# Moving the relation one-hot from the Vector engine to GpSimd, and taking gather offsets straight from the resident source-index table

A Trainium2 kernel in raw Bass, reviewed for correctness before it was run.

## The reference

~~~python
import numpy as np
import jax
import jax.numpy as jnp
def _softmax(x, axis=-1):
    return jax.nn.softmax(x, axis=axis)
def _gelu(x):
    return jax.nn.gelu(x, approximate=True)
def _silu(x):
    return jax.nn.silu(x)
def _sigmoid(x):
    return jax.nn.sigmoid(x)
def _layernorm(x, axis=-1, eps=1e-05):
    m = jnp.mean(x, axis=axis, keepdims=True)
    v = jnp.var(x, axis=axis, keepdims=True)
    return (x - m) / jnp.sqrt(v + eps)
def _scatter_add(tgt, idx, src, axis=0):
    return tgt.at[idx].add(src)
def _segment_sum(src, seg, n):
    return jax.ops.segment_sum(src, seg, n)
kernel_name = 'mk_gnn_preln_d1_gnn_r32_480b9d'
def setup_inputs(seed: int=0):
    np.random.seed(seed)
    _w = jnp.asarray
    def _rec_inputs():
        import jax
        import jax.numpy as jnp
        _gk = jax.random.key(seed)
        x = -0.000202 + 1 * jax.random.normal(jax.random.fold_in(_gk, 1), (50000, 128), jnp.float32)
        src = jax.random.randint(jax.random.fold_in(_gk, 2), (50000,), 0, 50000, jnp.int32)
        dst = jax.random.randint(jax.random.fold_in(_gk, 3), (50000,), 0, 50000, jnp.int32)
        _o = jnp.argsort(dst, stable=True)
        src = src[_o]
        dst = dst[_o]
        edge_type_32 = jax.random.randint(jax.random.fold_in(_gk, 12), (50000,), 0, 32, jnp.int32)
        edge_weight1 = jax.random.uniform(jax.random.fold_in(_gk, 13), (50000, 1), jnp.float32, 0.0, 0.999998)
        return (x, src, dst, edge_type_32, edge_weight1)
    x, src, dst, edge_type_32, edge_weight1 = _rec_inputs()
    def _L0_gnn_setup():
        import jax, jax.numpy as jnp
        import numpy as np
        N, E, D, F, R, B = (50000, 50000, 128, 128, 32, 8)
        key = jax.random.key(seed)
        ks = jax.random.split(key, 9)
        h = jax.random.normal(ks[0], (N, D), dtype=jnp.float32)
        src = jax.random.randint(ks[1], (E,), 0, N, dtype=jnp.int32)
        dst = jax.random.randint(ks[2], (E,), 0, N, dtype=jnp.int32)
        etype = jax.random.randint(ks[3], (E,), 0, R, dtype=jnp.int32)
        norm = jax.random.uniform(ks[4], (E, 1), dtype=jnp.float32)
        weight = jax.random.normal(ks[5], (B, D, F), dtype=jnp.float32) * (2.0 / (D + F)) ** 0.5
        w_comp = jax.random.normal(ks[6], (R, B), dtype=jnp.float32) * (2.0 / (R + B)) ** 0.5
        loop_weight = jax.random.normal(ks[7], (D, F), dtype=jnp.float32) * (2.0 / (D + F)) ** 0.5
        h_bias = jnp.zeros((F,), dtype=jnp.float32)
        return {'h': h, 'src': src, 'dst': dst, 'etype': etype, 'norm': norm, 'weight': weight, 'w_comp': w_comp, 'loop_weight': loop_weight, 'h_bias': h_bias}
    _L0_gnn_all = _L0_gnn_setup()
    _L0_gnn_in = {k: v for k, v in _L0_gnn_all.items() if k in ('weight', 'w_comp', 'loop_weight', 'h_bias')}
    del _L0_gnn_all
    return {'x': x, 'src': src, 'dst': dst, 'edge_type_32': edge_type_32, 'edge_weight1': edge_weight1, 'L0_gnn_weight': _L0_gnn_in['weight'], 'L0_gnn_w_comp': _L0_gnn_in['w_comp'], 'L0_gnn_loop_weight': _L0_gnn_in['loop_weight'], 'L0_gnn_h_bias': _L0_gnn_in['h_bias']}
def reference(x, src, dst, edge_type_32, edge_weight1, L0_gnn_weight, L0_gnn_w_comp, L0_gnn_loop_weight, L0_gnn_h_bias):
    import jax
    import jax.numpy as jnp
    def _L0_gnn_ref(h, src, dst, etype, norm, weight, w_comp, loop_weight, h_bias):
        import jax, jax.numpy as jnp
        import numpy as np
        N, E, D, F, R, B = (50000, 50000, 128, 128, 32, 8)
        n_nodes, d_in = h.shape
        n_rels = w_comp.shape[0]
        W_rel = jnp.einsum('rb,bdf->rdf', w_comp, weight)
        seg = etype * n_nodes + dst
        agg = jax.ops.segment_sum(h[src] * norm, seg, num_segments=n_rels * n_nodes)
        agg = agg.reshape(n_rels, n_nodes, d_in)
        node_repr = jnp.einsum('rnd,rdf->nf', agg, W_rel)
        node_repr = node_repr + h_bias + h @ loop_weight
        return jax.nn.relu(node_repr)
    h = jnp.maximum(_layernorm(x, axis=-1), 0.0)
    x = x + _L0_gnn_ref(h, src, dst, edge_type_32, edge_weight1, L0_gnn_weight, L0_gnn_w_comp, L0_gnn_loop_weight, L0_gnn_h_bias)
    return x
_drawn_inputs = setup_inputs
def setup_inputs(seed=0):
    import zlib
    import numpy as np
    out = dict(_drawn_inputs(seed))
    spreads = {'L0_gnn_h_bias': (0.0, 0.1)}
    factors = {}
    for name, (base, spread) in spreads.items():
        noise = np.random.default_rng([zlib.crc32(name.encode()), seed]).standard_normal(out[name].shape)
        drawn = base * np.exp(spread * noise) if base else spread * noise
        out[name] = jnp.asarray(drawn.astype(out[name].dtype))
    for name, factor in factors.items():
        out[name] = (out[name] * factor).astype(out[name].dtype)
    return out
~~~

## The kernel before

This version passed the check below.

Parts that the change does not touch are left out, as marked.

~~~python
from contextlib import ExitStack
import numpy as np
import concourse.bass as bass
from concourse import mybir
ALU = mybir.AluOpType
ACT = mybir.ActivationFunctionType
F32 = mybir.dt.float32
BF16 = mybir.dt.bfloat16
F16 = mybir.dt.float16
I32 = mybir.dt.int32
AX_X = mybir.AxisListType.X
P = 128
G = 4
RING = 3
TYPES = 7
EPS = 1e-5
CHUNKS = 2
DV = 2
NRING = 4
LRING = 8
SEG_P = 96
EARLY = 4
PICKED = 3
PREP = 7
PREP_STEPS = 14
PICK_STEP = PREP + EARLY * PREP_STEPS
SEG_STEP = 44
MODE_STORE = 40
SPAN = 8
ROW_STEPS = 8
ROW_EVERY = 4
# ... lines 32 to 40 left out
def beyond(g, n):
    return isinstance(g, int) and g >= n
def is_before(g, n):
    return isinstance(g, int) and g < n
def tiles_of(edges):
    return -(-edges // (P * G)) * G
def pad_node(nodes):
    return -(-nodes // P) * P
def build_layer(nc, x, src, dst_cols, dst, dst_next, type_rows, norm, weight, mix_weight, loop_weight, bias, out):
    N, D = x.shape
    NT = src.shape[1]
    NG = NT // G
    EP = NT * P
    B = weight.shape[0]
    R = mix_weight.shape[0] // G
    F = loop_weight.shape[1]
    NW = -(-N // P)
    LAST = N - (NW - 1) * P
    NGW = -(-NW // G)
    SEG = SEG_P * CHUNKS
    BINS = NGW * G + SPAN
    EARLY_ROWS = LRING * G * SEG
    DST_PAD = pad_node(N)
    NODE_ROWS = (NW + 1) * P
    DUMMY = EP + NODE_ROWS
    ROWS = DUMMY + P
    C = F + 1
    assert D == P and F == P and R * G == P and 2 * G * P <= 1024 and B == 8
    assert EARLY_ROWS <= 4 * RING * G * P and NG > PICK_STEP + 2 * G * PICKED
    assert DST_PAD == NW * P and BINS <= 511 and NG > RING and NGW > LRING and LRING % NRING == 0
    msgs = nc.dram_tensor("msgs", [ROWS, C], F32, kind="Internal").ap()
    mode = nc.dram_tensor("mode", [1, 1], I32, kind="Internal").ap()
    ctx = ExitStack()
    with ctx:
        def sb(name, shape, dt=F32):
            return ctx.enter_context(nc.sbuf_tensor(name, shape, dt))
        def psum(name, shape, dt=F32):
            return ctx.enter_context(nc.psum_tensor(name, shape, dt))
        def sem(name):
            return ctx.enter_context(nc.semaphore(name))
        iota_i = sb("iota_i", [P, P], I32)
        part_i = sb("part_i", [P, 1], I32)
        iota_n = sb("iota_n", [P, P])
        part_f = sb("part_f", [P, 1])
# ... lines 85 to 88 left out
        root = sb("root", [P, 1])
        win_i = sb("win_i", [P, BINS], I32)
        win_off = sb("win_off", [P, BINS])
        w_all = sb("w_all", [P, B, F])
        w_loop = sb("w_loop", [P, F])
        w_mix = sb("w_mix", [P, G * B])
        src_all = sb("src_all", [P, NT], I32)
        type_bc = sb("type_bc", [P, 2, TYPES, P], I32)
        kind_i = sb("kind_i", [P, 1], I32)
        kind_f = sb("kind_f", [P, 1])
        norm_all = sb("norm_all", [P, NT])
        dst_i = sb("dst_i", [P, NT], I32)
        dst_f = sb("dst_f", [P, NT])
        dst_c = sb("dst_c", [P, NT], I32)
        next_i = sb("next_i", [P, 1], I32)
        next_f = sb("next_f", [P, 1])
        first_bin = sb("first_bin", [P, 1], I32)
        first_binf = sb("first_binf", [P, 1])
        bins = sb("bins", [P, SPAN])
# ... lines 108 to 112 left out
        bin_count = sb("bin_count", [P, SPAN, BINS], F16)
        bad16 = sb("bad16", [P, 1], F16)
        ones16 = sb("ones16", [P, 1], F16)
        falls = sb("falls", [P, NT])
        bad = sb("bad", [P, 4])
        hist = sb("hist", [1, BINS + 1])
        ones_row = sb("ones_row", [1, BINS])
        upto = sb("upto", [1, BINS])
        start = sb("start", [1, BINS])
        start_c = sb("start_c", [1, BINS])
        node_row = sb("node_row", [1, BINS])
        big = sb("big", [1, BINS])
        row_tab = sb("row_tab", [1, BINS], I32)
        early_tab = sb("early_tab", [1, LRING * G], I32)
        mode_f = sb("mode_f", [1, 4])
        mode_i = sb("mode_i", [1, 1], I32)
        xg = sb("xg", [P, RING, G, D])
        stats = sb("stats", [P, RING, DV, 6])
        mv = sb("mv", [P, RING, DV, 2])
        squares = sb("squares", [P, RING, G - DV])
        neg_mean = sb("neg_mean", [P, RING, G])
        std = sb("std", [P, RING, G])
        h = sb("h", [P, RING, G, D])
        hT = sb("hT", [P, RING, G, P])
        idx = sb("idx", [P, RING, G], I32)
        hotT = sb("hotT", [P, RING, P])
        rstd = sb("rstd", [P, RING, G])
        gain = sb("gain", [P, RING, G])
        mix = sb("mix", [P, RING, G, B])
        z = sb("z", [P, RING, 3, F])
        u = sb("u", [P, RING, F])
        sum_a = sb("sum_a", [P, RING, F])
        sum_b = sb("sum_b", [P, RING, F])
        msg = sb("msg", [P, RING, G, C])
        xw = sb("xw", [P, LRING, G, D])
        nstats = sb("nstats", [P, NRING, G, 6])
        nmv = sb("nmv", [P, NRING, G, 2])
        nstd = sb("nstd", [P, NRING, G])
        nrstd = sb("nrstd", [P, NRING, G])
        shift = sb("shift", [P, NRING, G])
        hw = sb("hw", [P, NRING, G, D])
        hwT = sb("hwT", [P, NRING, G, P])
        seg = sb("seg", [P, LRING, G, CHUNKS, C])
        rel = sb("rel", [SEG_P, NRING, G, CHUNKS])
        pick = sb("pick", [P, NRING, G, CHUNKS, P])
        res = sb("res", [P, NRING, G, F])
        cz = sb("cz", [P, C])
        cm = sb("cm", [P, C])
        ccur = sb("ccur", [P, C])
# ... lines 162 to 164 left out
        cc = sb("cc", [P, 8])
        cidx = sb("cidx", [P, 1], I32)
        y_ps = [psum(f"y_ps{r}", [P, B, F]) for r in range(RING)]
        hT_ps = psum("hT_ps", [P, G, P])
        mix_ps = psum("mix_ps", [P, 512])
        free_first, free_next = (NT - 3) % RING, (NT - 2) % RING
        win_ps = [y_ps[free_first][:, 0:G, :], y_ps[free_first][:, G:2 * G, :],
                  y_ps[free_next][:, 0:G, :], y_ps[free_next][:, G:2 * G, :]]
        hwT_ps = [hT_ps[:, :, :], mix_ps[:, :].rearrange("p (t e) -> p t e", t=G)]
        s_iotas = sem("s_iotas")
        passed = {e: sem(f"passed_{e}") for e in ("sp", "pool", "dve")}
        s_step = sem("s_step")
        s_src = sem("s_src")
        s_types = [sem(f"s_types{q}") for q in range(2)]
        s_norm = sem("s_norm")
        s_dst = sem("s_dst")
        s_dst_c = sem("s_dst_c")
        s_consts = sem("s_consts")
        s_weights = sem("s_weights")
        s_loop = sem("s_loop")
        s_share = sem("s_share")
        s_floats = sem("s_floats")
        s_meta = sem("s_meta")
        s_limits = sem("s_limits")
        s_below = sem("s_below")
        s_bins = sem("s_bins")
        s_hist = sem("s_hist")
        s_start = sem("s_start")
        s_table = sem("s_table")
        s_idx = sem("s_idx")
        s_gather = [sem(f"s_gather{i}") for i in range(RING * G)]
        s_bn = sem("s_bn")
        s_mean = sem("s_mean")
        s_mean_act = sem("s_mean_act")
        s_squares = sem("s_squares")
        s_hot = sem("s_hot")
        s_std = sem("s_std")
        s_rstd = sem("s_rstd")
        s_gain = sem("s_gain")
        s_mix = sem("s_mix")
        s_relu = sem("s_relu")
        s_mix_ps = sem("s_mix_ps")
        s_hT = sem("s_hT")
        s_hT_sb = sem("s_hT_sb")
        s_y_high = sem("s_y_high")
        s_y = sem("s_y")
        s_z_high = sem("s_z_high")
        s_z = sem("s_z")
        s_u = sem("s_u")
        s_a = sem("s_a")
        s_b = sem("s_b")
        s_msg = sem("s_msg")
        s_dst_col = sem("s_dst_col")
        s_stored = [sem(f"s_stored{q}") for q in range(RING)]
# ... lines 219 to 248 left out
        X_WIN = x[0:(NW - 1) * P, :].rearrange("(w p) d -> p w d", p=P)
        OUT_WIN = out[0:(NW - 1) * P, :].rearrange("(w p) d -> p w d", p=P)
        LAST_FULL = NW - 1 - (NGW - 1) * G
        block = ctx.enter_context(nc.Block())
        @block.sync
        def _(sp):
            def load_types(c):
                if c >= 2:
                    sp.wait_ge(s_hot, (c - 1) * TYPES)
                groups = min(TYPES, NG - c * TYPES)
                for j in range(G):
                    sp.dma_start(type_bc[R * j:R * j + R, c % 2, 0:groups, :],
                                 type_rows[j:j + 1, c * TYPES:c * TYPES + groups, :].to_broadcast([R, groups, P])
                                 ).then_inc(s_types[c % 2], 16)
            sp.dma_start(src_all[:, :], src).then_inc(s_src, 16)
            load_types(0)
            sp.dma_start(norm_all[:, :], norm).then_inc(s_norm, 16)
            sp.dma_start(dst_c[:, :], dst_cols).then_inc(s_dst_c, 16)
            def store_messages(g, n, q):
                sp.wait_ge(s_msg, g * G + G)
                sp.wait_ge(s_dst_col, g + 1)
                sp.dma_start(msgs[g * G * P:(g + 1) * G * P, :].rearrange("(p t) c -> p (t c)", t=G),
                             msg[:, q, :, :].rearrange("p t c -> p (t c)")).then_inc(s_stored[q], 16)
                if g % TYPES == 0 and (g // TYPES + 1) * TYPES < NG:
                    load_types(g // TYPES + 1)
                if g == 1:
                    load_node_constants()
# ... lines 276 to 283 left out
            def load_windows(g, q, table, done, full=G, last=0):
                windows = full + (last > 0)
                _, rows = nc.values_load_multi_w_load_instructions(
                    table[0:1, bass.ds(g * G, windows)], (mybir.EngineType.SP,), min_val=0, max_val=ROWS - SEG,
                    skip_runtime_bounds_check_because="first_row is clamped to EP - SEG or counts compacted rows")
                for j, row in enumerate(rows):
                    sp.dma_start(seg[0:SEG_P, q, j, :, :].rearrange("p c f -> p (c f)"),
                                 msgs[bass.ds(row, SEG), :].rearrange("(p c) f -> p (c f)", c=CHUNKS)
                                 ).then_inc(done, 16)
            for g in range(NG):
# ... lines 294 to 307 left out
            with sp.If(compact > 0):
                with sp.Fori(0, NW + 2) as w:
                    sp.wait_ge(c_zero, w + 1)
                    hold(sp, passed["sp"])
                    sp.dma_start(msgs[bass.ds(w * P + EP, P), :], cz[:, :]).then_inc(c_zero_st, 16)
                with sp.Fori(0, NT) as t:
                    sp.dma_start(cm[:, :], msgs[bass.ds(t * P, P), :]).then_inc(c_load, 16)
                    sp.wait_ge(c_st, t * 16 + 16)
                    hold(sp, passed["sp"])
                sp.wait_ge(n_rel, EARLY)
                for q in range(LRING):
                    sp.wait_ge(n_seg[q], 16 * G)
                    load_windows(q, q, row_tab, c_reload)
            def reload_windows(g, n, q, full=G, last=0):
                sp.wait_ge(n_res, g - (LRING - 1))
                load_windows(g, q, row_tab, n_seg[q], full, last)
            sweep(sp, NGW - 1, reload_windows, LRING, LRING, LRING)
            g = NGW - 1
            reload_windows(g, g // LRING, g % LRING, LAST_FULL, LAST)
        @block.gpsimd
        def _(pool):
            nc.gpsimd.iota(iota_i[:, :], [[1, P]], base=0, channel_multiplier=0).then_inc(s_iotas, 1)
            nc.gpsimd.iota(part_i[:, :], [[0, 1]], base=0, channel_multiplier=1).then_inc(s_iotas, 1)
            nc.gpsimd.iota(win_i[:, :], [[P, BINS]], base=0, channel_multiplier=0).then_inc(s_iotas, 1)
            pool.wait_ge(s_src, 16)
            def add_pair(t, r):
                pool.wait_ge(s_z, t + 1)
                nc.gpsimd.tensor_tensor(u[:, r, :], z[:, r, 0, :], z[:, r, 1, :], ALU.add).then_inc(s_u, 1)
            def dst_column(g, n, q):
                if not is_before(g, RING):
                    pool.wait_ge(s_stored[q], n * 16)
                nc.gpsimd.tensor_copy(msg[:, q, :, F:C], dst_c[:, bass.ds(g * G, G)].unsqueeze(2)).then_inc(s_dst_col, 1)
            def gains(g, q):
                if is_before(g, 1):
                    pool.wait_ge(s_norm, 16)
                pool.wait_ge(s_rstd, g + 1)
                if not is_before(g, RING):
                    pool.wait_ge(s_mix, g - (RING - 1))
                nc.gpsimd.tensor_tensor(gain[:, q, :], norm_all[:, bass.ds(g * G, G)], rstd[:, q, :],
                                        ALU.mult).then_inc(s_gain, 1)
            def relative(g, n, q, done, windows=G):
                r = q % NRING
                nc.gpsimd.tensor_tensor(rel[:, r, 0:windows, :], seg[0:SEG_P, q, 0:windows, :, F],
                                        win_off[0:SEG_P, bass.ds(g * G, windows)].unsqueeze(2).to_broadcast(
                                            [SEG_P, windows, CHUNKS]), ALU.subtract).then_inc(done, 1)
            def ask_x(g):
                pool.dma_start(xw[:, g, :, :], X_WIN[:, g * G:(g + 1) * G, :]).then_inc(n_x[g], 16)
            def early_windows(g):
                for w in range(EARLY):
                    if g == PREP + w * PREP_STEPS - 4:
                        ask_x(w)
                    if g == PICK_STEP - 7 + w:
                        pool.wait_ge(n_seg[w], 16 * G)
                        relative(w, 0, w, n_rel)
            def gathers(g, n, q):
                if not beyond(g, NG):
                    if not is_before(g, RING):
                        pool.wait_ge(s_gather[q * G + G - 1], n * 16)
                    nc.gpsimd.tensor_copy(idx[:, q, :], src_all[:, bass.ds(g * G, G)]).then_inc(s_idx, 1)
                    pool.wait_ge(s_idx, g + 1)
                    if not is_before(g, RING):
                        pool.wait_ge(s_relu, g * G - (RING - 1) * G)
                if g == 2:
                    gains(0, 0)
                for j in range(G):
                    if not beyond(g, NG):
                        nc.gpsimd.indirect_dma_start(
                            xg[:, q, j, :], None, x, bass.IndirectOffsetOnAxis(ap=idx[:, q, j:j + 1], axis=0)
                        ).then_inc(s_gather[q * G + j], 16)
                    if j == 2 and not is_before(g, 3):
                        gains(g - 2, (q - 2) % RING)
                    if not is_before(g, 3):
                        add_pair(g * G + (j - 3 * G), (q * G + j) % RING)
                if not is_before(g, 2):
                    if is_before(g, 3):
                        pool.wait_ge(s_dst_c, 16)
                    dst_column(g - 2, round_before(n, q, 2), (q - 2) % RING)
                early_windows(g)
            sweep(pool, NG, gathers)
            gathers(NG, NG // RING, NG % RING)
            for g in range(EARLY, EARLY + 2):
                ask_x(g)
            gathers(NG + 1, (NG + 1) // RING, (NG + 1) % RING)
            for g in range(EARLY + 2, LRING):
                ask_x(g)
            pool.wait_ge(s_table, 16)
            compact = pool.value_load(mode, min_val=0, max_val=1)
            for t in range((NG - 1) * G, NT):
                add_pair(t, t % RING)
            with pool.If(compact > 0):
                pool.wait_ge(c_zero_st, (NW + 2) * 16)
                with pool.Fori(0, NT) as t:
                    pool.wait_ge(c_idx, t + 1)
                    hold(pool, passed["pool"])
                    nc.gpsimd.indirect_dma_start(
                        ccur[:, :], None, msgs, bass.IndirectOffsetOnAxis(ap=cidx[:, :], axis=0)).then_inc(c_cur, 16)
                    pool.wait_ge(c_new, t + 1)
                    hold(pool, passed["pool"])
                    nc.gpsimd.indirect_dma_start(
                        msgs, bass.IndirectOffsetOnAxis(ap=cidx[:, :], axis=0), ccur[:, :], None).then_inc(c_st, 16)
                    pool.wait_ge(c_st, t * 16 + 16)
                pool.wait_ge(c_reload, LRING * G * 16)
# ... lines 410 to 413 left out
            def store_results(g, q, full=G, last=0):
                r = q % NRING
                pool.wait_ge(n_res, g + 1)
                if full:
                    pool.dma_start(OUT_WIN[:, bass.ds(g * G, full), :], res[:, r, 0:full, :]).then_inc(n_out[r], 16)
                if last:
                    pool.dma_start(out[(NW - 1) * P:N, :], res[0:last, r, full, :]).then_inc(n_out[r], 16)
            def load_x(g, n, q, full=G, last=0):
                store_results(g - LRING, q)
                if full:
                    pool.dma_start(xw[:, q, 0:full, :], X_WIN[:, bass.ds(g * G, full), :]).then_inc(n_x[q], 16)
                if last:
                    pool.dma_start(xw[0:last, q, full, :], x[(NW - 1) * P:N, :]).then_inc(n_x[q], 16)
                window_relative(g - LAG, round_before(n, q, LAG, LRING), (q - LAG) % LRING)
            LAG = 3
# ... lines 429 to 444 left out
            for r in range(NRING):
                pool.wait_ge(n_out[r], 16 * (len(range(r, NGW, NRING)) + (r == last_g % NRING and LAST_FULL > 0)))
        @block.scalar
        def _(act):
# ... lines 449 to 461 left out
            def group_means(g, n, q):
# ... lines 463 to 466 left out
                for j in range(DV, G):
                    act.wait_ge(s_gather[q * G + j], n * 16 + 16)
                    nc.scalar.activation(h[:, q, j, :], xg[:, q, j, :], ACT.Copy, scale=-1.0 / D,
                                         accum_out=neg_mean[:, q, j:j + 1]).then_inc(s_mean_act, 1)
            def group_squares(g, q):
                for j in range(DV, G):
                    act.wait_ge(s_mean_act, g * (G - DV) + (j - DV + 1))
                    nc.scalar.activation(h[:, q, j, :], xg[:, q, j, :], ACT.Square, bias=neg_mean[:, q, j:j + 1],
                                         accum_out=squares[:, q, j - DV:j - DV + 1]).then_inc(s_squares, 1)
            def window_std(g, q):
# ... lines 477 to 568 left out
        def _(pe):
# ... lines 570 to 588 left out
            def step(g, n, q):
# ... lines 590 to 596 left out
                messages(2)
                pe.wait_ge(s_hot, g + 1)
                if not is_before(g, 1):
                    pe.wait_ge(s_mix, g)
                nc.tensor.matmul(mix_ps[:, P:P + G * B], hotT[:, q, :], w_mix[:, :],
                                 start=True, stop=True).then_inc(s_mix_ps, 1)
                if is_before(g, 1):
                    count_bins(0)
# ... lines 605 to 662 left out
        def _(dve):
# ... lines 664 to 670 left out
            nc.vector.tensor_copy(win_off[:, :], win_i[:, :])
            nc.vector.tensor_scalar(kind_i[:, :], part_i[:, :], R - 1, None, ALU.bitwise_and).then_inc(s_step, 1)
            dve.wait_ge(s_step, 1)
            nc.vector.tensor_scalar(ident[:, :], iota_n[:, :], part_f[:, 0:1], None, ALU.is_equal)
            nc.vector.tensor_scalar(below[:, :], iota_n[:, :], part_f[:, 0:1], None, ALU.is_lt)
            nc.vector.tensor_copy(kind_f[:, :], kind_i[:, :])
            nc.vector.tensor_scalar(bin_n[:, :], win_off[:, :], 1.0 / P, None, ALU.mult).then_inc(s_step, 1)
            def bin_limits():
                dve.wait_ge(s_dst, 32)
                nc.vector.tensor_copy(dst_f[:, :], dst_i[:, :]).then_inc(s_floats, 1)
                nc.vector.tensor_copy(next_f[:, :], next_i[:, :])
                nc.vector.tensor_scalar(first_bin[:, :], dst_i[:, 0:1], P.bit_length() - 1, None,
                                        ALU.logical_shift_right).then_inc(s_step, 1)
                dve.wait_ge(s_step, 3)
                nc.vector.tensor_copy(first_binf[:, :], first_bin[:, :]).then_inc(s_step, 1)
                dve.wait_ge(s_step, 4)
                nc.vector.tensor_scalar(bins[:, :], iota_n[:, 0:SPAN], first_binf[:, 0:1], None, ALU.add).then_inc(s_step, 1)
                dve.wait_ge(s_step, 5)
                nc.vector.tensor_scalar(limits[:, :], bins[:, :], float(P), P - 0.5, ALU.mult,
                                        ALU.add).then_inc(s_limits, 1)
            def check_order():
                nc.vector.tensor_tensor(falls[:, 0:NT - 1], dst_f[:, 0:NT - 1], dst_f[:, 1:NT], ALU.is_gt)
                nc.vector.tensor_tensor(falls[:, NT - 1:NT], dst_f[:, NT - 1:NT], next_f[:, :],
                                        ALU.is_gt).then_inc(s_step, 1)
                dve.wait_ge(s_step, 6)
                nc.vector.tensor_reduce(bad[:, 0:1], falls[:, :], AX_X, ALU.max).then_inc(s_step, 1)
            def bin_counts(half):
                lo, hi = half * (SPAN // 2), (half + 1) * (SPAN // 2)
# ... lines 699 to 701 left out
                else:
                    nc.vector.tensor_scalar(bad[:, 1:2], below_sum[:, SPAN - 1:SPAN], NT - 0.5, None,
                                            ALU.is_lt).then_inc(s_step, 1)
                lo1 = max(lo, 1)
                nc.vector.tensor_tensor(in_bin[:, lo1:hi], below_sum[:, lo1:hi], below_sum[:, lo1 - 1:hi - 1],
                                        ALU.subtract).then_inc(s_share, 1)
                dve.wait_ge(s_share, 2 * half + 1)
                nc.vector.tensor_scalar(in_bin[:, lo1:hi], in_bin[:, lo1:hi], 0.5, None, ALU.mult).then_inc(s_share, 1)
                if half == 1:
                    dve.wait_ge(s_step, 8)
                    nc.vector.tensor_tensor(bad16[:, :], bad[:, 0:1], bad[:, 1:2], ALU.max)
                dve.wait_ge(s_share, 2 * half + 2)
                for k in range(lo, hi):
                    ins = nc.vector.tensor_scalar(bin_count[:, k, :], bin_n[:, :], bins[:, k:k + 1], in_bin[:, k:k + 1],
                                                  ALU.is_equal, ALU.mult)
                ins.then_inc(s_bins, 1)
            def copy_hist():
# ... lines 719 to 721 left out
            def row_step(k):
# ... lines 723 to 725 left out
                elif k == 1:
                    nc.vector.tensor_scalar(node_row[:, :], win_off[0:1, :], float(EP), None, ALU.add)
                    nc.vector.tensor_scalar(big[:, :], hist[:, 0:BINS], float(SEG), None, ALU.is_gt).then_inc(s_step, 1)
                elif k == 2:
                    dve.wait_ge(s_step, 9)
                    nc.vector.tensor_reduce(mode_f[:, 0:1], big[:, :], AX_X, ALU.max)
                elif k == 3:
                    nc.vector.tensor_tensor(start[:, :], upto[:, :], hist[:, 0:BINS], ALU.subtract).then_inc(s_step, 1)
                elif k == 4:
                    dve.wait_ge(s_step, 10)
                    nc.vector.tensor_tensor(mode_f[:, 1:2], mode_f[:, 0:1], hist[:, BINS:BINS + 1], ALU.add)
                    nc.vector.tensor_scalar(start_c[:, :], start[:, :], float(EP - SEG), None,
                                            ALU.min).then_inc(s_step, 1)
                elif k == 5:
                    dve.wait_ge(s_step, 11)
                    nc.vector.tensor_scalar(mode_f[:, 2:3], mode_f[:, 1:2], 0.5, None, ALU.is_gt)
                    nc.vector.tensor_scalar(early_tab[:, :], start[:, 0:LRING * G], float(EARLY_ROWS - SEG), None, ALU.min)
                elif k == 6:
                    nc.vector.tensor_tensor(upto[:, :], node_row[:, :], start_c[:, :], ALU.subtract).then_inc(s_step, 1)
                else:
                    dve.wait_ge(s_step, 12)
                    nc.vector.tensor_copy(mode_i[:, :], mode_f[:, 2:3])
                    nc.vector.scalar_tensor_tensor(out=row_tab[:, :], in0=upto[:, :], scalar=mode_f[0:1, 2:3],
# ... lines 749 to 773 left out
            def message(g, n, q, j):
                r = (q * G + j) % RING
                if j == 0 and not is_before(g, RING):
                    dve.wait_ge(s_stored[q], n * 16)
                dve.wait_ge(s_a, g * (2 * G) + 2 * j + 2)
                nc.vector.tensor_tensor(msg[:, q, j, 0:F], sum_a[:, r, :], sum_b[:, r, :], ALU.add).then_inc(s_msg, 1)
            def tile_slot(g, n, q, j, more):
                now = not is_before(g, 1) and not beyond(g, NG + 1)
                p = g - 1, round_before(n, q), (q - 1) % RING
                b = p if j else (g - 2, round_before(n, q, 2), (q - 2) % RING)
                bj = (j - 1) % G
                past = not is_before(g, 1 if j else 2)
                an, aq = round_after(n, q), (q + 1) % RING
                if now:
                    sum_high(p[0], p[2], j, 5)
                if past:
                    sum_low(b[0], b[2], bj, 2)
                if now:
                    sum_high(p[0], p[2], j, 6)
                if past:
                    sum_low(b[0], b[2], bj, 3)
                if more:
                    dve.wait_ge(s_gather[aq * G + j], an * 16 + 16)
                    if j == 0 and not is_before(g, RING - 1):
                        dve.wait_ge(s_bn, g * (2 * DV) - (RING - 2) * (2 * DV))
                        dve.wait_ge(s_std, g - (RING - 2))
                        dve.wait_ge(s_relu, g * G - (RING - 2) * G)
                    nc.vector.bn_stats(stats[:, aq, j, :], xg[:, aq, j, :]).then_inc(s_bn, 1)
                if now:
                    sum_high(p[0], p[2], j, 7)
                if more:
                    dve.wait_ge(s_bn, g * (2 * DV) + (2 * DV + 2 * j + 1))
                if past:
                    message(*b, bj)
                if more:
                    nc.vector.bn_aggr(mv[:, aq, j, :], stats[:, aq, j, :]).then_inc(s_bn, 1)
            def one_hot(g, q):
                if not is_before(g, RING):
                    dve.wait_ge(s_mix_ps, g - (RING - 1))
                if g % TYPES == 0:
                    dve.wait_ge(s_types[g // TYPES % 2], 16 * G * (g // TYPES // 2 + 1))
                nc.vector.tensor_scalar(hotT[:, q, :], type_bc[:, g // TYPES % 2, g % TYPES, :], kind_f[:, 0:1], None,
                                        ALU.is_equal).then_inc(s_hot, 1)
            def means(g, q):
                dve.wait_ge(s_bn, g * (2 * DV) + 2 * DV)
                nc.vector.tensor_scalar(neg_mean[:, q, 0:DV], mv[:, q, :, 0], -1.0, None, ALU.mult).then_inc(s_mean, 1)
            def picks(r, first, windows):
                shape = [SEG_P, (windows - first) * CHUNKS, P]
                return nc.vector.tensor_tensor(
                    pick[0:SEG_P, r, first:windows, :, :].rearrange("p j c n -> p (j c) n"),
                    iota_n[0:SEG_P, :].unsqueeze(1).to_broadcast(shape),
                    rel[:, r, first:windows, :].rearrange("p j c -> p (j c)").unsqueeze(2).to_broadcast(shape),
                    ALU.is_equal)
            def window_stats(g, n, q, tiles, x_loads=1):
                r = q % NRING
                if 0 in tiles:
                    dve.wait_ge(n_x[q], n * 16 + 16 * x_loads)
                for j in tiles:
                    nc.vector.bn_stats(nstats[:, r, j, :], xw[:, q, j, :]).then_inc(n_bn, 1)
            def window_rows(g, q, first=0, windows=G):
                r = q % NRING
                if not is_before(g, NRING):
                    dve.wait_ge(n_y, g - (NRING - 1))
                dve.wait_ge(n_rel, g + 1)
                return picks(r, first, windows)
            def window_means(g, q):
                r = q % NRING
# ... lines 841 to 853 left out
            def early_windows(g):
                k, odd = (g - PREP) // 2, (g - PREP) % 2
                w, o = k // (PREP_STEPS // 2), k % (PREP_STEPS // 2)
                if not odd and 0 <= w < EARLY:
                    if o < G:
                        window_stats(w, 0, w, range(o, o + 1))
# ... lines 860 to 865 left out
                w, j = (g - PICK_STEP) // (2 * G), (g - PICK_STEP) % (2 * G) // 2
                if not odd and 0 <= w < PICKED:
                    ins = window_rows(w, w, j, j + 1)
                    if j == G - 1:
                        ins.then_inc(n_pick, 1)
            def step(g, n, q):
                more, here = not beyond(g, NG - 1), not beyond(g, NG)
                tile_slot(g, n, q, 0, more)
                tile_slot(g, n, q, 1, more)
                if here:
                    dve.wait_ge(s_std, g + 1)
                    if not is_before(g, RING):
                        dve.wait_ge(s_gain, g - (RING - 1))
                    nc.vector.reciprocal(rstd[:, q, :], std[:, q, :]).then_inc(s_rstd, 1)
                if more:
                    means(g + 1, (q + 1) % RING)
                tile_slot(g, n, q, 2, False)
                if here:
                    dve.wait_ge(s_gain, g + 1)
                    dve.wait_ge(s_mix_ps, g + 1)
                    nc.vector.tensor_tensor(mix[:, q, :, :],
                                            mix_ps[:, P:P + G * B].rearrange("p (t b) -> p t b", t=G),
                                            gain[:, q, :].unsqueeze(2).to_broadcast([P, G, B]),
                                            ALU.mult).then_inc(s_mix, 1)
                tile_slot(g, n, q, 3, False)
                if more:
                    one_hot(g + 1, (q + 1) % RING)
                early_windows(g)
                if g % ROW_EVERY == 0 and 0 < g <= ROW_STEPS * ROW_EVERY:
                    row_step(g // ROW_EVERY - 1)
            bin_limits()
            check_order()
            bin_counts(0)
            for j in range(DV):
                dve.wait_ge(s_gather[j], 16)
                nc.vector.bn_stats(stats[:, 0, j, :], xg[:, 0, j, :]).then_inc(s_bn, 1)
                dve.wait_ge(s_bn, 2 * j + 1)
                nc.vector.bn_aggr(mv[:, 0, j, :], stats[:, 0, j, :]).then_inc(s_bn, 1)
            one_hot(0, 0)
            means(0, 0)
            bin_counts(1)
            step(0, 0, 0)
            copy_hist()
            sweep(dve, NG - 1, step, first=1)
            step(NG - 1, (NG - 1) // RING, (NG - 1) % RING)
            dve.wait_ge(s_table, 16)
            compact = dve.value_load(mode, min_val=0, max_val=1)
            step(NG, NG // RING, NG % RING)
            last = NG - 1, (NG - 1) // RING, (NG - 1) % RING
            sum_low(last[0], last[2], G - 1, 2)
            sum_low(last[0], last[2], G - 1, 3)
            message(*last, G - 1)
            with dve.If(compact > 0):
                nc.vector.memset(cz[:, 0:F], 0.0)
                nc.vector.tensor_scalar(cz[:, F:C], part_f[:, :], -float(P), None, ALU.add).then_inc(c_own, 1)
                with dve.Fori(0, NW + 2) as w:
                    dve.wait_ge(c_own, w + 1)
                    nc.vector.tensor_scalar(cz[:, F:C], cz[:, F:C], float(P), None, ALU.add).then_inc(c_own, 1)
                    dve.wait_ge(c_own, w + 2)
                    nc.vector.tensor_copy(cc[:, 7:8], cz[:, F:C]).then_inc(c_zero, 1)
                    dve.wait_ge(c_zero_st, w * 16 + 16)
                    hold(dve, passed["dve"])
                with dve.Fori(0, NT) as t:
                    tile_dst = cm[:, F:C]
                    dve.wait_ge(c_load, t * 16 + 16)
                    nc.vector.tensor_scalar(cdst[:, :], ones[:, :], tile_dst, None, ALU.mult).then_inc(c_dst, 1)
                    dve.wait_ge(c_row, t + 1)
                    nc.vector.tensor_scalar(ceq[:, :], hT_ps[:, 0, :], tile_dst, None, ALU.is_equal).then_inc(c_step, 1)
                    nc.vector.tensor_scalar(cc[:, 1:2], tile_dst, N - 0.5, None, ALU.is_gt).then_inc(c_step, 1)
                    nc.vector.scalar_tensor_tensor(out=cc[:, 3:4], in0=part_f[:, :], scalar=float(DUMMY - EP),
                                                   in1=tile_dst, op0=ALU.add, op1=ALU.subtract).then_inc(c_step, 1)
# ... lines 937 to 983 left out
def kernel(**inputs):
# ... lines 985 to 988 left out
    def give(name, a):
        arrays[name] = np.ascontiguousarray(a)
        args.append(nc.dram_tensor(name, arrays[name].shape, mybir.dt.from_np(arrays[name].dtype),
                                   kind="ExternalInput").ap())
    N = inputs["x"].shape[0]
    tiles = tiles_of(inputs["src"].shape[0])
# ... lines 995 to 1005 left out
    R, B = w_comp.shape
# ... lines 1007 to 1020 left out
    args.append(nc.dram_tensor("out", inputs["x"].shape, F32, kind="ExternalOutput").ap())
# ... lines 1022 to 1025 left out
~~~

## The change

The change takes work off the Vector engine, which carries the statistics, sums and messages of the edge loop, by building each group's one-hot relation matrix `hotT` on GpSimd between gather issues. GpSimd no longer copies four index columns into a staging ring: each indirect DMA reads its offsets directly from `src_all`, which stays resident. That removes the `idx` buffer, the `s_idx` semaphore and two waits per group. One-hots run one group behind the gathers, so the tensor engine still has its operand before the mix matmul.

~~~diff
--- before.py
+++ after.py
@@ -133,9 +133,8 @@
         neg_mean = sb("neg_mean", [P, RING, G])
         std = sb("std", [P, RING, G])
         h = sb("h", [P, RING, G, D])
         hT = sb("hT", [P, RING, G, P])
-        idx = sb("idx", [P, RING, G], I32)
         hotT = sb("hotT", [P, RING, P])
         rstd = sb("rstd", [P, RING, G])
         gain = sb("gain", [P, RING, G])
         mix = sb("mix", [P, RING, G, B])
@@ -190,9 +189,8 @@
         s_bins = sem("s_bins")
         s_hist = sem("s_hist")
         s_start = sem("s_start")
         s_table = sem("s_table")
-        s_idx = sem("s_idx")
         s_gather = [sem(f"s_gather{i}") for i in range(RING * G)]
         s_bn = sem("s_bn")
         s_mean = sem("s_mean")
         s_mean_act = sem("s_mean_act")
@@ -336,8 +334,15 @@
             def dst_column(g, n, q):
                 if not is_before(g, RING):
                     pool.wait_ge(s_stored[q], n * 16)
                 nc.gpsimd.tensor_copy(msg[:, q, :, F:C], dst_c[:, bass.ds(g * G, G)].unsqueeze(2)).then_inc(s_dst_col, 1)
+            def one_hot(g, q):
+                if not is_before(g, RING):
+                    pool.wait_ge(s_mix_ps, g - (RING - 1))
+                if g % TYPES == 0:
+                    pool.wait_ge(s_types[g // TYPES % 2], 16 * G * (g // TYPES // 2 + 1))
+                nc.gpsimd.tensor_scalar(hotT[:, q, :], type_bc[:, g // TYPES % 2, g % TYPES, :], kind_f[:, 0:1], None,
+                                        ALU.is_equal).then_inc(s_hot, 1)
             def gains(g, q):
                 if is_before(g, 1):
                     pool.wait_ge(s_norm, 16)
                 pool.wait_ge(s_rstd, g + 1)
@@ -361,24 +366,25 @@
                         relative(w, 0, w, n_rel)
             def gathers(g, n, q):
                 if not beyond(g, NG):
                     if not is_before(g, RING):
-                        pool.wait_ge(s_gather[q * G + G - 1], n * 16)
-                    nc.gpsimd.tensor_copy(idx[:, q, :], src_all[:, bass.ds(g * G, G)]).then_inc(s_idx, 1)
-                    pool.wait_ge(s_idx, g + 1)
-                    if not is_before(g, RING):
                         pool.wait_ge(s_relu, g * G - (RING - 1) * G)
                 if g == 2:
                     gains(0, 0)
                 for j in range(G):
                     if not beyond(g, NG):
                         nc.gpsimd.indirect_dma_start(
-                            xg[:, q, j, :], None, x, bass.IndirectOffsetOnAxis(ap=idx[:, q, j:j + 1], axis=0)
+                            xg[:, q, j, :], None, x, bass.IndirectOffsetOnAxis(ap=src_all[:, g * G + j:g * G + j + 1], axis=0)
                         ).then_inc(s_gather[q * G + j], 16)
+                    if j == 1 and not is_before(g, 2):
+                        one_hot(g - 1, (q - 1) % RING)
                     if j == 2 and not is_before(g, 3):
                         gains(g - 2, (q - 2) % RING)
                     if not is_before(g, 3):
                         add_pair(g * G + (j - 3 * G), (q * G + j) % RING)
+                if g == 0:
+                    pool.wait_ge(s_step, 2)
+                    one_hot(0, 0)
                 if not is_before(g, 2):
                     if is_before(g, 3):
                         pool.wait_ge(s_dst_c, 16)
                     dst_column(g - 2, round_before(n, q, 2), (q - 2) % RING)
@@ -806,15 +812,8 @@
                 if past:
                     message(*b, bj)
                 if more:
                     nc.vector.bn_aggr(mv[:, aq, j, :], stats[:, aq, j, :]).then_inc(s_bn, 1)
-            def one_hot(g, q):
-                if not is_before(g, RING):
-                    dve.wait_ge(s_mix_ps, g - (RING - 1))
-                if g % TYPES == 0:
-                    dve.wait_ge(s_types[g // TYPES % 2], 16 * G * (g // TYPES // 2 + 1))
-                nc.vector.tensor_scalar(hotT[:, q, :], type_bc[:, g // TYPES % 2, g % TYPES, :], kind_f[:, 0:1], None,
-                                        ALU.is_equal).then_inc(s_hot, 1)
             def means(g, q):
                 dve.wait_ge(s_bn, g * (2 * DV) + 2 * DV)
                 nc.vector.tensor_scalar(neg_mean[:, q, 0:DV], mv[:, q, :, 0], -1.0, None, ALU.mult).then_inc(s_mean, 1)
             def picks(r, first, windows):
@@ -887,10 +886,8 @@
                                             mix_ps[:, P:P + G * B].rearrange("p (t b) -> p t b", t=G),
                                             gain[:, q, :].unsqueeze(2).to_broadcast([P, G, B]),
                                             ALU.mult).then_inc(s_mix, 1)
                 tile_slot(g, n, q, 3, False)
-                if more:
-                    one_hot(g + 1, (q + 1) % RING)
                 early_windows(g)
                 if g % ROW_EVERY == 0 and 0 < g <= ROW_STEPS * ROW_EVERY:
                     row_step(g // ROW_EVERY - 1)
             bin_limits()
@@ -900,9 +897,8 @@
                 dve.wait_ge(s_gather[j], 16)
                 nc.vector.bn_stats(stats[:, 0, j, :], xg[:, 0, j, :]).then_inc(s_bn, 1)
                 dve.wait_ge(s_bn, 2 * j + 1)
                 nc.vector.bn_aggr(mv[:, 0, j, :], stats[:, 0, j, :]).then_inc(s_bn, 1)
-            one_hot(0, 0)
             means(0, 0)
             bin_counts(1)
             step(0, 0, 0)
             copy_hist()
~~~

## The check

The check is the build for the chip, then a run in the instruction-level simulator with its race detector on. The run must end, and the outputs must be finite and agree with the reference within bounds. The ways it can end:

A. it passes
B. a data race: two accesses to the same memory (SBUF, PSUM or DRAM) that nothing orders, a PSUM bank conflict among them
C. a semaphore race: a wait that different increments can meet, or an increment or clear that is not ordered with a wait and can change what the wait sees
D. deadlock or hang: instructions wait on each other for ever, whether the build finds the cycle, the simulator stops, or the run times out
E. NaN or inf turns up in an output or on the way
F. wrong values: finite, but they differ from the reference by more than the check allows
G. a read of memory that was never written or still holds another tile's data, or an access out of bounds
H. the build refuses the kernel: no space, an operand or instruction that the hardware rules do not allow, or a check of the builder such as low-precision accumulation
I. the chip stops the program with an error

## The review, before the run

**Gather offsets.** `src_all` is written once, and `pool.wait_ge(s_src, 16)` precedes every use. Nothing rewrites it, so a gather in flight cannot lose its offsets. The slice `src_all[:, g * G + j:g * G + j + 1]` is a [P, 1] column like the old one. The index is static: the old one-hot's `type_bc[..., g % TYPES, :]` and the `early_windows` comparisons already needed integer `g`. Safe.

**Removed wait on `s_gather[q * G + G - 1]`.** Reuse of `xg[:, q, j]` and of its semaphore now rests on `pool.wait_ge(s_relu, g * G - (RING - 1) * G)`. At group g this means every relu through group g-3 has finished.
- For j >= DV, ACT itself waits on `s_gather` in `group_means` before its relu.
- For j < DV, the chain is DVE's gather wait, `s_bn`, `s_mean`, then the relu.
- Tiles 0 to 2 already depended on this chain. Safe, though the relu body is not shown.

**`hotT` ring.** GpSimd writes it and PE reads it. Overwriting slot q at group g needs the matmul of g-3, and `s_mix_ps >= g - 2` gives that. PE waits `s_hot >= g + 1`. Safe.

**`kind_f`.** DVE writes it just before `bin_n`, whose increment brings `s_step` to 2. GpSimd waits for 2 before `one_hot(0, 0)`. `ident` and `below` also precede that increment, so PE still inherits them through `s_hot`. Safe.

**`type_bc` halves.** SP reloads a half only after `s_hot >= (c - 1) * TYPES`, which now counts GpSimd's reads. Safe.

**Steady-state cycles.** `one_hot(g)` runs in `gathers(g + 1)` at j == 1, and `gains(g)` runs in `gathers(g + 2)`. DVE step g needs both, and PE needs the one-hot first. The one-hot waits only for the mix matmul of three groups earlier and, when `g % TYPES == 0`, for SP's type load, issued seven groups earlier in `store_messages` (at g = 0, at the start). No cycle here. `gains(0, 0)` precedes `one_hot(1)`, and `one_hot(0)` has already been issued in trip 0.

**Operand rules.** The GpSimd operands are all in SBUF: an int32 stream, an fp32 pointer scalar and an fp32 output. Relation numbers are small, so the comparison is exact.

**The tail deserves the least trust.** GpSimd runs `gathers` for 0..NG-1, then `gathers(NG, ...)` and `gathers(NG + 1, ...)` to drain `gains` and `dst_column`, which lag by two. The one-hot lags by one, yet its guard is only `if j == 1 and not is_before(g, 2)`. There is no upper bound, and `beyond(g, NG)` covers only the gather itself. So `gathers(NG)` correctly builds group NG-1, and `gathers(NG + 1)` calls `one_hot(NG)`, a group that does not exist. The old DVE call sat under `if more:` and stopped at NG-1.

Numbers: 50000 edges at 512 per group give NG = 98, which is 14 * TYPES.
- In `one_hot(98)`, `wait_ge(s_mix_ps, 96)` can be met.
- `98 % 7 == 0`, so it then waits on `s_types[14 % 2]`, that is `s_types[0]`, for `16 * 4 * (14 // 2 + 1) = 512`.
- `load_types` runs for chunks 0..13 only, because at g = 91 the test `(13 + 1) * 7 < 98` is false.
- The even chunks 0, 2, ..., 12 are seven loads of 64, so `s_types[0]` stops at 448.

GpSimd blocks for ever at j == 1, before `gains(97)` at j == 2. DVE's `wait_ge(s_gain, 98)` in step 97 is then never met, so DVE, PE, ACT and SP stall behind it. If NG were not a multiple of seven, the extra call would skip this wait and only build an unused one-hot.

All earlier trips look ordered, so no race should be reported before the stall. Unseen PE and ACT lines leave a little doubt, as does builder acceptance of the GpSimd `tensor_scalar`.

Chances: A 3%, B 4%, C 2%, D 86%, E 0%, F 1%, G 1%, H 3%, I 0%.
Forecast: D

## The result

The version deadlocked.

~~~text
DeadlockException: Deadlock detected!
simulate(): machine quiescent with 25 timeline(s) still parked — deadlock:
  core 0 I-11846: parked on SemWait { wait: SyncWait { sync_type: semaphore, id: 143, ant_name: Some("s_mix"), wait_mode: sem_ge_imm, wait_value: Some(98), wait_reg: None }, receive_overhead_ns: 4 }
  core 0 I-14984: parked on DeviceAcquire { device: Engine { engine: PE, component: WAIT_STAGE }, role: OTHER, parts: DeviceParts { mask: 65535, mode: 0 } }
  core 0 I-14984: parked on SemWait { wait: SyncWait { sync_type: semaphore, id: 153, ant_name: Some("s_a"), wait_mode: sem_ge_imm, wait_value: Some(772), wait_reg: None }, receive_overhead_ns: 29 }
  core 0 I-14985: parked on DeviceAcquire { device: Engine { engine: PE, component: WAIT_STAGE }, role: OTHER, parts: DeviceParts { mask: 65535, mode: 0 } }
  core 0 I-14987: parked on DeviceAcquire { device: Engine { engine: PE, component: WAIT_STAGE }, role: OTHER, parts: DeviceParts { mask: 65535, mode: 0 } }
  core 0 I-14988: parked on DeviceAcquire { device: Engine { engine: PE, component: WAIT_STAGE }, role: OTHER, parts: DeviceParts { mask: 65535, mode: 0 } }
  core 0 I-14990: parked on DeviceAcquire { device: Engine { engine: PE, component: WAIT_STAGE }, role: OTHER, parts: DeviceParts { mask: 65535, mode: 0 } }
  core 0 I-24558: parked on SemWait { wait: SyncWait { sync_type: semaphore, id: 152, ant_name: Some("s_u"), wait_mode: sem_ge_imm, wait_value: Some(386), wait_reg: None }, receive_overhead_ns: 7 }
  core 0 I-24560: parked on DeviceAcquire { device: Engine { engine: DVE, component: WAIT_STAGE }, role: OTHER, parts: DeviceParts { mask: 65535, mode: 0 } }
  core 0 I-24562: parked on DeviceAcquire { device: Engine { engine: DVE, component: WAIT_STAGE }, role: OTHER, parts: DeviceParts { mask: 65535, mode: 0 } }
  core 0 I-6401: parked on SemWait { wait: SyncWait { sync_type: semaphore, id: 106, ant_name: Some("s_types0"), wait_mode: sem_ge_imm, wait_value: Some(512), wait_reg: None }, receive_overhead_ns: 35 }
  core 0 I-6403: parked on DeviceAcquire { device: Engine { engine: Pool, component: WAIT_STAGE }, role: OTHER, parts: DeviceParts { mask: 65535, mode: 0 } }
  core 0 I-6405: parked on DeviceAcquire { device: Engine { engine: Pool, component: WAIT_STAGE }, role: OTHER, parts: DeviceParts { mask: 65535, mode: 0 } }
  core 0 I-653: parked on SemWait { wait: SyncWait { sync_type: semaphore, id: 155, ant_name: Some("s_msg"), wait_mode: sem_ge_imm, wait_value: Some(388), wait_reg: None }, receive_overhead_ns: 0 }
  The program has branches, so an instruction said to be still to come may never run.
[cut]
~~~

## The repair

A later version passed the same check. Against the failing version:

~~~diff
--- before.py
+++ after.py
@@ -369,19 +369,19 @@
                     if not is_before(g, RING):
                         pool.wait_ge(s_relu, g * G - (RING - 1) * G)
                 if g == 2:
                     gains(0, 0)
                 for j in range(G):
                     if not beyond(g, NG):
                         nc.gpsimd.indirect_dma_start(
                             xg[:, q, j, :], None, x, bass.IndirectOffsetOnAxis(ap=src_all[:, g * G + j:g * G + j + 1], axis=0)
                         ).then_inc(s_gather[q * G + j], 16)
-                    if j == 1 and not is_before(g, 2):
+                    if j == 1 and not is_before(g, 2) and not beyond(g, NG + 1):
                         one_hot(g - 1, (q - 1) % RING)
                     if j == 2 and not is_before(g, 3):
                         gains(g - 2, (q - 2) % RING)
                     if not is_before(g, 3):
                         add_pair(g * G + (j - 3 * G), (q * G + j) % RING)
                 if g == 0:
                     pool.wait_ge(s_step, 2)
                     one_hot(0, 0)
                 if not is_before(g, 2):
~~~

## Why

**The fault.** In the failing version GpSimd builds one-hots inside `gathers`, one group behind, under `if j == 1 and not is_before(g, 2):`. This guard has no upper end. After the sweep GpSimd also runs `gathers(NG, ...)` and `gathers(NG + 1, ...)`, because `gains` and `dst_column` lag by two groups. The one-hot lags by one, so the second extra call runs `one_hot(NG, ...)` for a group that does not exist. The Vector engine's old call stood under `if more:` and ended at group NG - 1.

**The arithmetic.** 50000 edges make 392 tiles, so NG = 98 with G = 4. In `one_hot(98)`:
- `pool.wait_ge(s_mix_ps, 96)` needs only the mix matmul of group 95.
- `98 % 7 == 0` holds, so GpSimd waits on `s_types[14 % 2]`, which is `s_types[0]`, for 16 * 4 * (14 // 2 + 1) = 512.
- SP calls `load_types(0)` once, then a further chunk only while `(g // TYPES + 1) * TYPES < NG`. At g = 84 this is 91 < 98 and loads chunk 13. At g = 91 it is 98 < 98, which is false.
- Half 0 therefore receives chunks 0, 2, ..., 12: seven chunks of 64, or 448 in all.

No printed line supplies the missing 64, and the run ended with the wait unmet. This is a wait whose producer stops short, and the other engines only stall behind it.

**Order on GpSimd in `gathers(99)`.** At j = 0 comes `add_pair(384)`, which can bring `s_u` to 385. At j = 1 comes `one_hot(98)`, the waiter. Behind it stand `add_pair(385)`, then `gains(97)` at j = 2, then `dst_column(97)`.

**The message fits.**
- I-6401 waits on `s_types0` for 512, with Pool instructions queued after it.
- `s_u` for 386 needs `add_pair(385)`, which stands directly behind `one_hot(98)`.
- `s_mix` for 98 needs the mix of group 97, hence `gains(97)`.
- `s_msg` for 388 is 96 * 4 + 4, the value SP waits for in `store_messages(96)`.
- `s_a` for 772 is 96 * 8 + 4, the value `message` uses for tile 1 of group 96. That this tile's sum needs `add_pair(385)` is inferred, since the lines of the sums are not printed.

**The repair.** It adds `and not beyond(g, NG + 1)`. `beyond(99, 99)` is true, so the call in `gathers(99)` disappears, while `gathers(98)` still builds group 97, the last real one. This cures the fault. It removes work that has no group and leaves every needed wait in place. `s_hot` now ends at 98, one per group.

**Not involved.** The repaired version keeps the removal of `idx` and `s_idx`, the offsets read from `src_all`, the dropped `s_gather` wait, `pool.wait_ge(s_step, 2)` and the one-hot on GpSimd. It passed with all of them.

**Not settled.** The list is cut, and most semaphore waits print no engine, so some waiters cannot be matched to a line. Were NG not a multiple of seven, `one_hot(NG)` would skip the `s_types` wait and write a `hotT` slot that no later group reads. By the code that should not hang; not run.

## On a chip

Yes, a chip would hang too: GpSimd would wait for 512 on a semaphore that stops at 448, and the engines behind it would stall until the execute times out. This rests on the code's counts and on the Trainium skill's page "Debugging Trainium Hangs", which names unsatisfiable semaphore waits as one kernel-level cause; not run on a chip.

## The review in hindsight

The review named the place, the wait and both numbers, and chose D. The step that decided it was following the drain calls past the loop and comparing lags: "The one-hot lags by one, yet its guard is only `if j == 1 and not is_before(g, 2)`." It then evaluated `one_hot(98)` and counted SP's loads up to the false test at g = 91, which gave 512, the value in the tool's text, against 448.

It has one small flaw. It says "DVE's `wait_ge(s_gain, 98)` in step 97 is then never met, so DVE, PE, ACT and SP stall behind it." The printed report shows no `s_gain` wait. It shows `s_u` for 386, next to instructions queued on DVE.

The code printed above fits that, though the lines that wait on `s_u` are left out. `add_pair(385)` stands after `one_hot(98)` in the same j = 1 pass, and tile 385 is tile 1 of group 96. Step 97 of the Vector engine works on that group's sums in `tile_slot` calls placed before its `s_gain` wait. So the review's list of work held up should have begun with `add_pair(385)`, ahead of `gains(97)`. Neither the cause nor the letter changes.

## What to carry to other kernels

When a step moves to another engine's pipelined loop, compare its lag with the lags of the steps already there. A drain run long enough for the longest lag calls a shorter-lag step on trips that do not exist, unless that step has an upper guard of its own. Evaluate each wait on those trips with real sizes and total the increments the producer can ever make. Here the extra call waited for 512 on a semaphore that ends at 448, and the wait was reached because the group count is a multiple of the reload period.
